# A change to a kernel

A Trainium2 kernel in Tile for eight cores. Each change is traced through the code before it is run; then its result is given, and at the end why.

## The inputs

From the reference program:

~~~python
kernel_name = 'mk_sandwich_d1_jaxref_r4_623ace'
~~~

The reference program's inputs, by name, type and shape, before any split over the cores:

~~~text
L0_attn_x: bfloat16 [2, 2048, 256]
L0_attn_ln1_g: bfloat16 [256]
L0_attn_ln1_b: bfloat16 [256]
L0_attn_ln2_g: bfloat16 [256]
L0_attn_ln2_b: bfloat16 [256]
L0_attn_time_decay: bfloat16 [256]
L0_attn_time_first: bfloat16 [256]
L0_attn_time_mix_k: bfloat16 [256]
L0_attn_time_mix_v: bfloat16 [256]
L0_attn_time_mix_r: bfloat16 [256]
L0_attn_att_Wk: bfloat16 [256, 256]
L0_attn_att_Wv: bfloat16 [256, 256]
L0_attn_att_Wr: bfloat16 [256, 256]
L0_attn_att_Wo: bfloat16 [256, 256]
L0_attn_cm_k: bfloat16 [256]
L0_attn_cm_r: bfloat16 [256]
L0_attn_ffn_Wk: bfloat16 [1024, 256]
L0_attn_ffn_Wr: bfloat16 [256, 256]
L0_attn_ffn_Wv: bfloat16 [256, 1024]
L0_ffn_ln1_g: bfloat16 [256]
L0_ffn_ln1_b: bfloat16 [256]
L0_ffn_ln2_g: bfloat16 [256]
L0_ffn_ln2_b: bfloat16 [256]
L0_ffn_Wq: bfloat16 [256, 256]
L0_ffn_Wk: bfloat16 [256, 256]
L0_ffn_Wv: bfloat16 [256, 256]
L0_ffn_Wo: bfloat16 [256, 256]
L0_ffn_Wg: bfloat16 [256, 8]
L0_ffn_W1: bfloat16 [8, 256, 1024]
L0_ffn_b1: bfloat16 [8, 1024]
L0_ffn_W2: bfloat16 [8, 1024, 256]
L0_ffn_b2: bfloat16 [8, 256]
~~~

## The kernel

This version passes the check below. Parts that the changes do not touch are left out, as marked.

~~~python
# ... lines 1 to 4 stand in the diff
HB = mybir.dt.bfloat16
FH = mybir.dt.float16
AF = mybir.ActivationFunctionType
ALU = mybir.AluOpType
AX = mybir.AxisListType
PSUM = bass.MemoryType.PSUM
EPS = 1e-5
# ... lines 12 to 17 stand in the diff
    tab = np.zeros((8, 26), np.float32)
    for pid in range(8):
        b, r = divmod(pid, 4)
        for R in range(8):
            rb, rr = divmod(R, 4)
            ok = rb == b and rr < r
            tab[pid, R] = 512.0 * (r - 1 - rr) if ok else 0.0
            tab[pid, 8 + R] = 1.0 if ok else 0.0
            tab[pid, 16 + R] = 0.0 if ok else NEG
        tab[pid, 24] = 1.0 if r else 0.0
        tab[pid, 25] = 0.0 if r else NEG
    return tab
def kernel(tc, ins, outs):
    nc = tc.nc
    out = outs[0]
    A = lambda n: ins["L0_attn_" + n]
    B = lambda n: ins["L0_ffn_" + n]
# ... lines 35 to 53 stand in the diff
        ph = (pid * 512 + 4095) & 4095
        ph2 = (pid * 512 + 4094) & 4095
# ... lines 56 to 98 stand in the diff
        def bn(pool, src, n, P=128, tag=""):
            mv = pool.tile([P, n, 2], F, name="mv" + tag)
            for i in range(n):
                st = pool.tile([P, 6], F, name="st" + tag, bufs=4)
                V.bn_stats(st[:], src(i))
                V.bn_aggr(mv[:, i, :], st[:])
            return mv
        def rstd(pool, mv, n, scale, bias, P=128, tag=""):
            r = pool.tile([P, n], F, name="rs" + tag)
            S.activation(r[:], mv[:, :, 1], AF.Ln, scale=scale, bias=bcol(bias)[:P, :])
            S.activation(r[:], r[:], AF.Exp, scale=-0.5)
            return r
        bc = {}
        def bcol(v):
            if v not in bc:
                t = cp.tile([128, 1], F, name="bc%d" % len(bc))
                V.memset(t[:], v)
                bc[v] = t
            return bc[v]
        E1 = EPS * EPS
# ... lines 119 to 157 stand in the diff
                        n = min(4, nrow - r0)
                        t = pp.tile([128, 512], HB, name="tw", bufs=2, tag="tp")
# ... lines 160 to 209 stand in the diff
            V.memset(ppx[:, :, 0:1], NEG)
            V.tensor_scalar(ppx[:, :, 1:2], kS[:, :, 0:1], hmask, hneg, op0=ALU.mult, op1=ALU.add)
            V.tensor_scalar(aax[:, :, 1:2], vS[:, :, 0:1], hmask, None, op0=ALU.mult)
            for ot in range(2):
                V.tensor_copy(bbx[:, ot, 1:2], hmask)
            e1 = ap.tile([128, 2, 511], F, name="e1")
            e2 = ap.tile([128, 2, 511], F, name="e2")
            e2v = ap.tile([128, 2, 511], F, name="e2v")
# ... lines 218 to 228 stand in the diff
            sm = ap.tile([128, 3, 2], F, name="smr")
            V.tensor_copy(sm[:], st[:, :, :, 512])
            sall = ap.tile([128, 8, 3, 2], F, name="sall")
            with tc.collective(replica_groups=ALL, shared_outs=[sall[:]], sems=1) as cc:
# ... lines 233 to 247 stand in the diff
            V.tensor_copy(b1T[:], b1p[:])
# ... lines 249 to 296 stand in the diff
            for ot in range(2):
                T.matmul(psx[0:1, :256], lhsT=rw[:, ot, 0:1], rhs=woT[:, ot, :], start=ot == 0, stop=ot == 1)
            V.tensor_add(x1h[:], psx[0:1, :256], x0h[0:1, :])
            for i in range(4):
                ps = mm()
                for ot in range(2):
                    T.matmul(ps[:, :256], lhsT=rw[:, ot, 1 + i * 128:1 + (i + 1) * 128], rhs=woT[:, ot, :], start=ot == 0, stop=ot == 1)
                V.tensor_add(x1[:, i, :], ps[:, :256], x0[:, i, :])
            mv2h = bn(ap, lambda i: x1h[:, :], 1, P=1, tag="h")
            mv2 = bn(ap, lambda i: x1[:, i, :], 4, tag="a")
            t2h = rstd(ap, mv2h, 1, 1.0, EPS, P=1, tag="h2")
            t2 = rstd(ap, mv2, 4, 1.0, EPS, tag="a2")
            z2 = ap.tile([128, 4, 256], FH, name="zz")
            z2h = ap.tile([1, 256], FH, name="z2h")
            V.tensor_scalar(z2h[:], x1h[:], mv2h[:, 0, 0:1], t2h[:], op0=ALU.subtract, op1=ALU.mult)
            for i in range(4):
                V.tensor_scalar(z2[:, i, :], x1[:, i, :], mv2[:, i, 0:1], t2[:, i:i + 1], op0=ALU.subtract, op1=ALU.mult)
            xcT = ap.tile([128, 2, 513], FH, name="xcT")
            zt = tp()
            zth = pp.tile([128, 2, 2], FH, name="sm", bufs=1)
            for ct in range(2):
                T.transpose(zth[:, ct, 0:1], z2h[:, ct * 128:(ct + 1) * 128], identh[0:1, 0:1])
                for i in range(4):
                    T.transpose(zt[:, ct, i * 128:(i + 1) * 128], z2[:, i, ct * 128:(ct + 1) * 128], identh[:])
            for ct in range(2):
# ... lines 322 to 343 stand in the diff
                for ct in range(2):
                    T.matmul(ps[:, :256], lhsT=xr2[:, ct, i * 128:(i + 1) * 128], rhs=frT[:, ct, :], start=ct == 0, stop=ct == 1)
                V.tensor_scalar(sg[:, i, :], ps[:, :256], -40.0, None, op0=ALU.max)
                S.activation(sg[:, i, :], sg[:, i, :], AF.Exp, scale=-1.0)
                S.activation(sg[:, i, :], sg[:, i, :], AF.Ln, bias=bcol(1.0)[:, :])
                S.activation(sg[:, i, :], sg[:, i, :], AF.Exp, scale=-1.0)
            x2 = ap.tile([128, 4, 256], F, name="x2")
            for i in range(4):
                ps = mm()
                for h in range(8):
                    T.matmul(ps[:, :256], lhsT=kk[:, h, i * 128:(i + 1) * 128], rhs=fvT[:, h, :], start=h == 0, stop=h == 7)
                V.tensor_mul(x2[:, i, :], ps[:, :256], sg[:, i, :])
                V.tensor_add(x2[:, i, :], x2[:, i, :], x1[:, i, :])
            mv3 = bn(ap, lambda i: x2[:, i, :], 4, tag="a")
            t3 = rstd(ap, mv3, 4, 1.0, EPS, tag="a1")
            for i in range(4):
                V.tensor_scalar(y[:, i, :], x2[:, i, :], mv3[:, i, 0:1], t3[:, i:i + 1], op0=ALU.subtract, op1=ALU.mult)
                V.tensor_add(y[:, i, :], y[:, i, :], xo[:, i, :])
            mv4 = bn(ap, lambda i: y[:, i, :], 4, tag="a")
            t4 = rstd(ap, mv4, 4, 1 + EPS, E1, tag="a2")
            t5 = rstd(ap, mv4, 4, 1.0, EPS, tag="a1")
            z4 = ap.tile([128, 4, 256], FH, name="zz")
            for i in range(4):
                V.tensor_scalar(z4[:, i, :], y[:, i, :], mv4[:, i, 0:1], t4[:, i:i + 1], op0=ALU.subtract, op1=ALU.mult)
            for i in range(4):
                G.tensor_scalar(z0[:, i, :], y[:, i, :], mv4[:, i, 0:1], t5[:, i:i + 1], op0=ALU.subtract, op1=ALU.mult)
            wkg = ap.tile([128, 2, 256], FH, name="wkg")
            for ct in range(2):
                G.tensor_scalar(wkg[:, ct, :], wk[:, ct, :], par(11, ct), 0.0, op0=ALU.mult, op1=ALU.add)
            zt = tp()
            for ct in range(2):
                for i in range(4):
                    T.transpose(zt[:, ct, i * 128:(i + 1) * 128], z4[:, i, ct * 128:(ct + 1) * 128], identh[:])
            zT = ap.tile([128, 2, 512], FH, name="zT")
            hT = ap.tile([128, 2, 512], FH, name="hT")
            for ct in range(2):
                S.copy(zT[:, ct, :], zt[:, ct, :])
# ... lines 381 to 388 stand in the diff
                for ct in range(2):
                    T.matmul(ps[:], lhsT=wkg[:, ct, hl * 128:(hl + 1) * 128], rhs=zT[:, ct, :], start=ct == 0, stop=ct == 1)
                V.tensor_copy(ks[:, hl, :], ps[:])
                S.activation(sqk[:, hl, :], ps[:], AF.Square)
            for hl in range(2):
                ps = mm()
                for ct in range(2):
                    T.matmul(ps[:], lhsT=wq[:, ct, hl * 128:(hl + 1) * 128], rhs=hT[:, ct, :], start=ct == 0, stop=ct == 1)
                V.tensor_scalar(qs[:, hl, :], ps[:], 0.25, None, op0=ALU.mult)
                S.activation(sqq[:, hl, :], ps[:], AF.Square, scale=0.25)
            for i in range(4):
                ps = mm()
                for ct in range(2):
                    T.matmul(ps[:, :256], lhsT=hT[:, ct, i * 128:(i + 1) * 128], rhs=wv[:, ct, :], start=ct == 0, stop=ct == 1)
                src = ps[:, :256].rearrange("p (h s d) -> p s h d", h=2, s=8)
                V.tensor_copy(vs[:, :, i, :].rearrange("p s (h d) -> p s h d", h=2), src)
            nk = ap.tile([8, 2], F, name="nk")
            cs = ap.tile([8, 2, 512], F, name="cs")
            csh = ap.tile([8, 2, 512], FH, name="csh")
            for hl in range(2):
                ps = mm()
                T.matmul(ps[0:8, :], lhsT=ind8t[:], rhs=sqk[:, hl, :], start=True, stop=True)
                V.reduce_sum(nk[:, hl:hl + 1], ps[0:8, :], axis=AX.X)
                V.tensor_scalar(nk[:, hl:hl + 1], nk[:, hl:hl + 1], GAMMA * GAMMA / (512.0 * 16.0), None, op0=ALU.mult)
                ps = mm()
# ... lines 414 to 440 stand in the diff
        for e in range(8):
            G.dma_start(out=w1[:, e], in_=B("W1")[e, :, :].rearrange("(n p) f -> p n f", p=128))
            G.dma_start(out=w2[:, e], in_=B("W2")[e, :, :].rearrange("(n p) d -> p n d", p=128))
        Va = wp.tile([128, 8, 4, 2, 32], FH, name="Va")
        V.memset(Va[:], 1.0)
        V.tensor_copy(Va[:, :, :, :, 0:16], Vr[:].rearrange("p r i (h d) -> p r i h d", h=2))
        onesh = wp.tile([128, 1], FH, name="onesh")
        V.memset(onesh[:], 1.0)
        of = out[:, :, :].rearrange("b t c -> (b t) c")
        def attend(bp, good):
            pools = []
            def ms(dt=F):
                return pools[-1].tile([128, 512], dt, name="ms" if dt == F else "mh", bufs=2 if len(pools) == 1 else 8, tag="ms")
            def post(rd, acc):
# ... lines 455 to 459 left out
                with tc.collective(replica_groups=ALL, shared_outs=[cl[:]], sems=1) as cc:
                    for s_ in range(2):
                        for hl in range(2):
                            o = 32 * hl + 16 * s_
                            cc.remote_dma_broadcast_einops(cl[:, s_, hl, :], ac[o:o + 16], remote_sem=cc.sems[0],
                                                           rearrange="R d S t -> S (R d) t")
                    cc.wait_inc(cc.sems[0], 64, acquire=[cl[:]])
                yield 2
                if good is not None:
                    gd = bp.tile([128, 2, 128], F, name="gd", bufs=2)
                    V.tensor_scalar(gd[:], cl[:, 1], L_LO, None, op0=ALU.is_ge)
                    V.scalar_tensor_tensor(gd[:], cl[:, 1], L_HI, gd[:], op0=ALU.is_le, op1=ALU.mult, accum_out=good[:, rd:rd + 1])
# ... lines 472 to 479 left out
                for hl in range(2):
                    T.matmul(ps[:, :256], lhsT=cn[:, hl, :], rhs=wo[:, hl, :], start=hl == 0, stop=hl == 1)
                V.tensor_add(xb[:], ps[:, :256], z0[:, rd, :])
                mv = bn(bp, lambda i: xb[:], 1, tag="e")
                yield 1
                t6 = rstd(bp, mv, 1, 1.0, EPS, tag="e")
                z5 = bp.tile([128, 256], FH, name="z5", bufs=2)
                V.tensor_scalar(z5[:], xb[:], mv[:, 0, 0:1], t6[:], op0=ALU.subtract, op1=ALU.mult)
                yield 2
                zt = ms(FH)
# ... lines 490 to 504 left out
                V.tensor_scalar(wt[:], lgs[:], srt[:, 0:1], None, op0=ALU.subtract)
                yield 1
                S.activation(wt[:], wt[:], AF.Exp)
                V.scalar_tensor_tensor(wt[:], lgs[:], srt[:, 1:2], wt[:], op0=ALU.is_ge, op1=ALU.mult, accum_out=ws[:])
                V.reciprocal(ws[:], ws[:])
                V.tensor_scalar(wt[:], wt[:], ws[:], None, op0=ALU.mult)
# ... lines 511 to 514 left out
                T.transpose(wtT[0:8, 0:128], wth[:], identh[:])
                wts = bp.tile([8, 128], FH, name="wts", bufs=2)
                V.tensor_copy(wts[:], wtT[0:8, 0:128])
                if last and good is not None:
                    with tc.collective(replica_groups=ALL, shared_outs=[goods[:]], sems=1) as cc:
                        cc.remote_dma_broadcast_einops(goods[:].rearrange("p r s -> p r s"), good[:], remote_sem=cc.sems[0], repeat="R p f -> S p R f")
                        cc.wait_inc(cc.sems[0], 16, acquire=[goods[:]])
# ... lines 522 to 524 left out
                    T.matmul(gp[0:1, 0:32], lhsT=onesh[:], rhs=gh[:], start=True, stop=True)
                    gs = bp.tile([1, 1], F, name="gs")
                    V.reduce_sum(gs[:], gp[0:1, 0:32], axis=AX.X)
                    V.tensor_scalar(flag[:], gs[:], 8 * 128 * 1024.0, None, op0=ALU.not_equal)
                yp = ms()
                T.matmul(yp[:, :256], lhsT=wts[:], rhs=b2t[:], start=True, stop=True)
# ... lines 531 to 533 left out
                for f4 in range(16):
                    ps = ms()[:].rearrange("p (k t) -> p k t", k=4)
                    for k in range(4):
                        e, f = divmod(4 * f4 + k, 8)
                        for ct in range(2):
                            T.matmul(ps[:, k, :], lhsT=w1[:, e, ct, f * 128:(f + 1) * 128], rhs=xt[:, ct, :], start=ct == 0, stop=ct == 1)
                    V.tensor_add(hp[:, 4 * f4:4 * f4 + 4, :], ps, b1T[:, 4 * f4:4 * f4 + 4].unsqueeze(2).to_broadcast([128, 4, 128]))
                    if f4 % 4:
                        yield 1
                yield 1
                order = [0, 1, 2, 3, 4, 5, 6, 7] if last else [6, 7, 0, 1, 2, 3, 4, 5]
                step = 1 if last else 2
# ... lines 546 to 552 stand in the diff
                    for f in range(8):
                        T.matmul(yp[:, :256], lhsT=h1[:, 8 * e + f, :], rhs=w2[:, e, f, :], start=f == 0, stop=f == 7)
                    V.scalar_tensor_tensor(xb[:], yp[:, :256], wt[:, e:e + 1], xb[:], op0=ALU.mult, op1=ALU.add)
                mv = bn(bp, lambda i: xb[:], 1, tag="f")
                yield 4
                t7 = rstd(bp, mv, 1, 1.0, EPS, tag="f")
                ob = bp.tile([128, 256], HB, name="ob", bufs=2)
                V.tensor_scalar(xb[:], xb[:], mv[:, 0, 0:1], t7[:], op0=ALU.subtract, op1=ALU.mult)
                V.tensor_add(ob[:], xb[:], y[:, rd, :])
                oall = bp.tile([128, 8, 256], HB, name="oall", bufs=2)
                with tc.collective(replica_groups=ALL, shared_outs=[oall[:]], sems=1) as cc:
                    cc.remote_dma_broadcast_einops(oall[:], ob[:], remote_sem=cc.sems[0], repeat="R p f -> S p R f")
                    cc.wait_inc(cc.sems[0], 16, acquire=[oall[:]])
                o4 = of.rearrange("(r i p) c -> i p r c", r=8, p=128)
                for h in range(2):
                    SY.dma_start(out=o4[rd, :, 4 * h:4 * h + 4, :], in_=oall[:, 4 * h:4 * h + 4, :])
            units = [(rd, kt, b, hl) for rd in range(4) for kt in range(16) for b in range(2) for hl in range(2)]
# ... lines 570 to 574 left out
            def av(g, pt):
                for i, (rd, kt, b, hl) in enumerate(g):
                    if (kt, b, hl) == (0, 0, 0):
                        accs[rd] = pp.tile([128, 512], F, name="acc", bufs=1)
                    j = 32 * (2 * b + hl)
                    T.matmul(accs[rd][j:j + 32, :], lhsT=Va[:, 4 * b + kt // 4, kt % 4, hl, :], rhs=pt[:, i, :],
                             start=kt == 0, stop=kt == 15)
                    if (kt, b, hl) == (15, 1, 1):
                        t_ = post(rd, accs[rd])
                        bg.append([next(t_), t_])
            with tc.tile_pool(name="tps", bufs=1, space=PSUM) as pp, tc.manual_schedule(engines={mybir.EngineType.PE, mybir.EngineType.Activation}):
                pools.append(pp)
                for n, g in enumerate(groups):
                    nb = 2 if n % 2 else 3
                    sp = pp.tile([128, nb, 512], F, name="spB" if n % 2 else "spA", bufs=1)
                    for i, (rd, kt, b, hl) in enumerate(g):
                        j = 32 * (2 * b + hl)
                        T.matmul(sp[:, i, :], lhsT=Kt[j:j + 32, 4 * b + kt // 4, (kt % 4) * 128:(kt % 4 + 1) * 128],
                                 rhs=Qt[j:j + 32, 4 * b:4 * b + 4, rd * 128:(rd + 1) * 128], start=True, stop=True)
# ... lines 594 to 606 left out
            with tc.tile_pool(name="eps", bufs=1, space=PSUM) as pp:
# ... lines 608 to 614 left out
        with tc.tile_pool(name="tp", bufs=1) as bp:
            attend(bp, good)
        bad = nc.values_load(flag[0:1, 0:1], min_val=0, max_val=1)
        with tc.If(bad != 0):
            with tc.tile_pool(name="fb", bufs=1) as fb, tc.tile_pool(name="fbs", bufs=1, space=PSUM) as fp:
# ... lines 620 to 636 left out
            with tc.tile_pool(name="tp2", bufs=1) as bp:
                attend(bp, None)
~~~

## The check

Each version is built for the chip and then run in the instruction-level simulator with its race detector on. The run must end, and the outputs must be finite and agree with the reference within bounds. A version can fail by a data race, a semaphore race, a deadlock, NaN or inf, wrong values, a read of memory that it has not written, or a refusal by the build. The simulator fills memory that was never written with NaN and refuses most reads of bytes that still belong to an earlier tile. Tile gives a tile its slot at its first write; tiles of one tag take their slots in the order in which the code first writes them, while other ready work may be reordered; a deadlock over slots is found when the kernel is built. The race detector takes semaphore waits and drains, with what follows from them, as order. Queue order serves between TensorE's matmuls and transposes, except in the row-tile case below; on another engine it does not order a compute instruction's write after an earlier compute instruction's read, whatever the distance. It also counts as data races, when nothing orders them, two engines on one PSUM bank and 32-partition quadrant, reads included; two matmuls from different row tiles of one tiling mode into one bank and quadrant; and two Pool instructions in which different Q7 cores both read or both write the same 16 partitions, the cores being counted from each operand's start partition. A wait on an engine's compute instruction covers its earlier compute instructions. Most reads of SBUF or PSUM bytes last written under another tensor's name are refused, padding included.

## Change 1, to the kernel above

~~~diff
--- before.py
+++ after.py
@@ -1,4 +1,6 @@
 import contextlib
+import math
+import ml_dtypes
 import numpy as np
 from concourse import bass, mybir
 F = mybir.dt.float32
@@ -12,6 +14,7 @@
 GAMMA = 3.4
 L_LO, L_HI = 1e-28, 1e30
 NEG = -1e38
+LS, LS_LN = 2.0 ** -40, -40 * math.log(2.0)
 def input_shard_spec():
     return {}
 def _tables():
@@ -35,19 +38,28 @@
     ALL = [list(range(8))]
     V, S, G, T, SY = nc.vector, nc.scalar, nc.gpsimd, nc.tensor, nc.sync
     pid = SY.partition_id()
-    S.preload_act_table_set("natural_log_exp_and_others")
     c_tab = nc.inline_tensor(_tables(), name="c_tab")
     eye = np.eye(128, dtype=np.float32)
-    c_eyeh = nc.inline_tensor(eye.astype(np.float16), name="c_eyeh")
+    c_eyeb = nc.inline_tensor(eye.astype(ml_dtypes.bfloat16), name="c_eyeb")
     c_iota = nc.inline_tensor(np.arange(513, dtype=np.float32)[None], name="c_iota")
-    ind8 = np.zeros((128, 8), np.float32)
+    ind8 = np.zeros((128, 8), ml_dtypes.bfloat16)
     ind8[np.arange(128), np.arange(128) // 16] = 1.0
     c_ind8 = nc.inline_tensor(ind8, name="c_ind8")
-    c_perm = nc.inline_tensor(np.array([[0, 1], [1, 0]], np.float16), name="c_perm")
+    c_perm = nc.inline_tensor(np.array([[0, 1], [1, 0]], ml_dtypes.bfloat16), name="c_perm")
     with tc.tile_pool(name="cp", bufs=1) as cp, contextlib.ExitStack() as _stk:
         astk = contextlib.ExitStack()
         ap = astk.enter_context(tc.tile_pool(name="ap", bufs=1))
         xf = A("x")[:, :, :].rearrange("b t c -> (b t) c")
+        def wload(name, src, eng, rows, pool=cp):
+            t = pool.tile([128, rows // 128, src.shape[1]], HB, name=name)
+            eng.dma_start(out=t[:], in_=src[:, :].rearrange("(n p) c -> p n c", p=128))
+            return t
+        identb = cp.tile([128, 128], HB, name="identb")
+        S.dma_start(out=identb[:], in_=c_eyeb[:, :])
+        wk_r = wload("wk_r", A("att_Wk"), S, 256, ap)
+        wv_r = wload("wv_r", A("att_Wv"), S, 256, ap)
+        wr_r = wload("wr_r", A("att_Wr"), S, 256, ap)
+        S.preload_act_table_set("natural_log_exp_and_others")
         xo = cp.tile([128, 4, 256], HB, name="xo")
         xh = cp.tile([2, 256], HB, name="xh")
         SY.dma_start(out=xo[:], in_=xf[bass.ds(pid * 512, 512), :].rearrange("(n p) c -> p n c", p=128))
@@ -56,43 +68,36 @@
         SY.dma_start(out=xh[0:1, :], in_=xf[bass.ds(ph, 1), :])
         SY.dma_start(out=xh[1:2, :], in_=xf[bass.ds(ph2, 1), :])
         tab = cp.tile([128, 26], F, name="tab")
+        perm = cp.tile([2, 2], HB, name="perm")
+        SY.dma_start(out=perm[:], in_=c_perm[:, :])
         SY.dma_start(out=tab[:], in_=c_tab[bass.ds(pid, 1), :].to_broadcast([128, 26]))
-        identh = cp.tile([128, 128], FH, name="identh")
-        S.dma_start(out=identh[:], in_=c_eyeh[:, :])
-        identb = cp.tile([128, 128], HB, name="identb")
-        V.tensor_copy(identb[:], identh[:])
-        prow = cp.tile([15, 256], HB, name="prow")
+        prow = cp.tile([7, 256], HB, name="prow")
+        prow2 = cp.tile([8, 256], HB, name="prow2")
         names = [A("ln1_g"), A("ln1_b"), A("time_mix_k"), A("time_mix_v"), A("time_mix_r"), A("time_decay"),
                  A("time_first"), A("ln2_g"), A("ln2_b"), A("cm_k"), A("cm_r"), B("ln1_g"), B("ln1_b"),
                  B("ln2_g"), B("ln2_b")]
         for i, n in enumerate(names):
-            (S, G)[i % 2].dma_start(out=prow[i:i + 1, :], in_=n[:].unsqueeze(0))
-        perm = cp.tile([2, 2], FH, name="perm")
-        S.dma_start(out=perm[:], in_=c_perm[:, :])
-        def wload(name, src, eng, rows, pool=cp):
-            t = pool.tile([128, rows // 128, src.shape[1]], HB, name=name)
-            eng.dma_start(out=t[:], in_=src[:, :].rearrange("(n p) c -> p n c", p=128))
-            return t
-        wk_r = wload("wk_r", A("att_Wk"), S, 256, ap)
-        wv_r = wload("wv_r", A("att_Wv"), S, 256, ap)
-        wr_r = wload("wr_r", A("att_Wr"), S, 256, ap)
-        wo_r = wload("wo_r", A("att_Wo"), G, 256, ap)
-        fk_r = wload("fk_r", A("ffn_Wk"), G, 1024, ap)
-        fr_r = wload("fr_r", A("ffn_Wr"), G, 256, ap)
-        fv_r = wload("fv_r", A("ffn_Wv"), G, 256, ap)
+            if i < 7:
+                G.dma_start(out=prow[i:i + 1, :], in_=n[:].unsqueeze(0))
+            else:
+                SY.dma_start(out=prow2[i - 7:i - 6, :], in_=n[:].unsqueeze(0))
         iota = ap.tile([128, 513], F, name="iota")
-        S.dma_start(out=iota[:], in_=c_iota[:, :].to_broadcast([128, 513]))
-        ind8t = cp.tile([128, 8], F, name="ind8t")
-        S.dma_start(out=ind8t[:], in_=c_ind8[:, :])
-        wq = wload("wq", B("Wq"), G, 256)
-        wk = wload("wk", B("Wk"), G, 256)
-        wv = wload("wv", B("Wv"), G, 256)
-        wo = wload("wo", B("Wo"), G, 256)
-        wg = wload("wg", B("Wg"), G, 256)
+        SY.dma_start(out=iota[:], in_=c_iota[:, :].to_broadcast([128, 513]))
+        wo_r = wload("wo_r", A("att_Wo"), SY, 256, ap)
+        fk_r = wload("fk_r", A("ffn_Wk"), SY, 1024, ap)
+        fr_r = wload("fr_r", A("ffn_Wr"), SY, 256, ap)
+        fv_r = wload("fv_r", A("ffn_Wv"), SY, 256, ap)
+        ind8t = cp.tile([128, 8], HB, name="ind8t")
+        SY.dma_start(out=ind8t[:], in_=c_ind8[:, :])
+        wk = wload("wk", B("Wk"), SY, 256)
+        wq = wload("wq", B("Wq"), SY, 256)
+        wv = wload("wv", B("Wv"), SY, 256)
+        wo = wload("wo", B("Wo"), SY, 256)
+        wg = wload("wg", B("Wg"), SY, 256)
         b1r = cp.tile([64, 128], HB, name="b1r")
-        G.dma_start(out=b1r[:], in_=B("b1")[:, :].rearrange("e (n f) -> (e n) f", f=128))
+        SY.dma_start(out=b1r[:], in_=B("b1")[:, :].rearrange("e (n f) -> (e n) f", f=128))
         b2t = cp.tile([8, 256], HB, name="b2t")
-        G.dma_start(out=b2t[:], in_=B("b2")[:, :])
+        SY.dma_start(out=b2t[:], in_=B("b2")[:, :])
         y = cp.tile([128, 4, 256], F, name="y")
         z0 = cp.tile([128, 4, 256], F, name="z0")
         hmask, hneg = tab[:, 24:25], tab[:, 25:26]
@@ -119,39 +124,68 @@
         bcol(E1)
         bcol(EPS)
         bcol(1.0)
+        bcol(LS)
+        bcol(LS_LN)
+        onesb = cp.tile([128, 128], HB, name="onesb")
+        V.memset(onesb[:], 1.0)
+        wz = ap.tile([128, 512], HB, name="wz")
+        V.memset(wz[:], 0.0)
         bcol(1e-12)
         with astk, tc.tile_pool(name="aps", bufs=1, space=PSUM) as pp:
             def tp():
                 return pp.tile([128, 2, 512], FH, name="tp", bufs=2)
             def mm():
-                return pp.tile([128, 512], F, name="mm", bufs=5)
+                return pp.tile([128, 512], F, name="mm", bufs=4)
+            identh = cp.tile([128, 128], FH, name="identh")
+            mv = bn(ap, lambda i: xo[:, i, :], 4, tag="a")
+            s2 = rstd(ap, mv, 4, 1 + EPS, E1, tag="a2")
             mvh = bn(ap, lambda i: xh[:, :], 1, P=2, tag="h")
-            mv = bn(ap, lambda i: xo[:, i, :], 4, tag="a")
             s2h = rstd(ap, mvh, 1, 1 + EPS, E1, P=2, tag="h2")
-            s2 = rstd(ap, mv, 4, 1 + EPS, E1, tag="a2")
+            s1 = rstd(ap, mv, 4, 1.0, EPS, tag="a1")
             s1h = rstd(ap, mvh, 1, 1.0, EPS, P=2, tag="h1")
-            s1 = rstd(ap, mv, 4, 1.0, EPS, tag="a1")
-            zz = ap.tile([128, 4, 256], FH, name="zz")
-            zh = ap.tile([2, 256], FH, name="zh")
-            for i in range(4):
-                V.tensor_scalar(zz[:, i, :], xo[:, i, :], mv[:, i, 0:1], s2[:, i:i + 1], op0=ALU.subtract, op1=ALU.mult)
-            V.tensor_scalar(zh[:], xh[:], mvh[:, 0, 0:1], s2h[:], op0=ALU.subtract, op1=ALU.mult)
-            x0 = ap.tile([128, 4, 256], F, name="x0")
-            x0h = ap.tile([2, 256], F, name="x0h")
-            for i in range(4):
-                G.tensor_scalar(x0[:, i, :], xo[:, i, :], mv[:, i, 0:1], s1[:, i:i + 1], op0=ALU.subtract, op1=ALU.mult)
-            G.tensor_scalar(x0h[:], xh[:], mvh[:, 0, 0:1], s1h[:], op0=ALU.subtract, op1=ALU.mult)
+            def parts(mvx, sx, n, P, tag):
+                nm = ap.tile([P, n], F, name="nm" + tag)
+                V.scalar_tensor_tensor(nm[:], mvx[:, :, 0], -1.0, sx[:], op0=ALU.mult, op1=ALU.mult)
+                res = []
+                for q, src in enumerate((sx, nm)):
+                    hb = ap.tile([P, n], HB, name="hb%d%s" % (q, tag))
+                    lo = ap.tile([P, n], F, name="lo%d%s" % (q, tag))
+                    V.tensor_copy(hb[:], src[:])
+                    V.tensor_sub(lo[:], src[:], hb[:])
+                    res += [src, lo]
+                return res
+            pk = parts(mv, s2, 4, 128, "a")
+            pkh = parts(mvh, s2h, 1, 2, "h")
+            dg = ap.tile([128, 4, 4, 128], HB, name="dg")
+            for i in range(4):
+                for q in range(4):
+                    V.tensor_scalar(dg[:, i, q, :], identb[:], pk[q][:, i:i + 1], None, op0=ALU.mult)
+            dgh = ap.tile([2, 4, 2], HB, name="dgh")
+            for q in range(4):
+                V.tensor_scalar(dgh[:, q, :], perm[:], pkh[q][:, 0:1], None, op0=ALU.mult)
             ptp = pp.tile([128, 2, 16], HB, name="sm", bufs=1)
             for ct in range(2):
-                T.transpose(ptp[:, ct, 0:15], prow[:, ct * 128:(ct + 1) * 128], identb[:15, :15])
+                T.transpose(ptp[:, ct, 0:7], prow[:, ct * 128:(ct + 1) * 128], identb[:7, :7])
             pT = cp.tile([128, 2, 16], F, name="pT")
-            V.tensor_copy(pT[:, :, 0:15], ptp[:, :, 0:15])
-            par = lambda i, ct: pT[:, ct, i:i + 1]
-            om = cp.tile([128, 2, 3], F, name="om")
-            V.tensor_scalar(om[:], pT[:, :, 2:5], -1.0, 1.0, op0=ALU.mult, op1=ALU.add)
+            pT2 = cp.tile([128, 2, 8], F, name="pT2")
+            V.tensor_copy(pT[:, :, 0:7], ptp[:, :, 0:7])
+            par = lambda i, ct: pT[:, ct, i:i + 1] if i < 7 else pT2[:, ct, i - 7:i - 6]
             wdec = cp.tile([128, 2], F, name="wdec")
             S.activation(wdec[:], pT[:, :, 5], AF.Exp)
             V.tensor_scalar(wdec[:], wdec[:], -1.0, None, op0=ALU.mult)
+            C1, C2 = 25.0, 55.0
+            uc = cp.tile([128, 2], F, name="uc")
+            V.tensor_scalar(uc[:], pT[:, :, 6], C1, None, op0=ALU.add)
+            zps = [mm(), mm()]
+            zph = pp.tile([128, 2, 2], F, name="sm", bufs=1)
+            for ct in range(2):
+                cs_ = slice(ct * 128, (ct + 1) * 128)
+                for i in range(4):
+                    for q in range(4):
+                        T.matmul(zps[ct][:, i * 128:(i + 1) * 128], lhsT=xo[:, i, cs_] if q < 2 else onesb[:], rhs=dg[:, i, q, :],
+                                 start=q == 0, stop=q == 3)
+                for q in range(4):
+                    T.matmul(zph[:, ct, :], lhsT=xh[:, cs_] if q < 2 else onesb[0:2, :], rhs=dgh[:, q, :], start=q == 0, stop=q == 3)
             def wT(dst_fn, src, nrow, ncol):
                 for ct in range(ncol):
                     for r0 in range(0, nrow, 4):
@@ -160,50 +194,52 @@
                         for r in range(n):
                             T.transpose(t[:, r * 128:(r + 1) * 128], src[:, r0 + r, ct * 128:(ct + 1) * 128], identb[:])
                         dst_fn(ct, r0 * 128, n * 128, t)
-            wcur = ap.tile([128, 3, 2, 256], FH, name="wcur")
-            wprv = ap.tile([128, 3, 2, 256], FH, name="wprv")
+            wT3 = ap.tile([128, 3, 2, 256], HB, name="wT3")
             for j, wr_ in enumerate((wk_r, wv_r, wr_r)):
-                def f(ct, o, n, t, j=j):
-                    S.activation(wcur[:, j, ct, :], t[:, :256], AF.Copy, scale=par(2 + j, ct))
-                    V.tensor_scalar(wprv[:, j, ct, :], t[:, :256], om[:, ct, j:j + 1], None, op0=ALU.mult)
-                wT(f, wr_, 2, 2)
-            xaT = ap.tile([128, 2, 514], FH, name="xaT")
-            zt = tp()
-            for ct in range(2):
-                for i in range(4):
-                    T.transpose(zt[:, ct, i * 128:(i + 1) * 128], zz[:, i, ct * 128:(ct + 1) * 128], identh[:])
-            zth = pp.tile([128, 2, 2], FH, name="sm", bufs=1)
-            for ct in range(2):
-                T.transpose(zth[:, ct, :], zh[:, ct * 128:(ct + 1) * 128], perm[:])
-            for ct in range(2):
-                V.tensor_scalar(xaT[:, ct, 0:2], zth[:, ct, :], par(0, ct), par(1, ct), op0=ALU.mult, op1=ALU.add)
+                wT(lambda ct, o, n, t, j=j: S.copy(wT3[:, j, ct, :], t[:, :256]), wr_, 2, 2)
+            xaT = ap.tile([128, 2, 514], F, name="xaT")
+            for ct in range(2):
+                V.tensor_scalar(xaT[:, ct, 0:2], zph[:, ct, :], par(0, ct), par(1, ct), op0=ALU.mult, op1=ALU.add)
             V.tensor_scalar(xaT[:, :, 0:2], xaT[:, :, 0:2], hmask, None, op0=ALU.mult)
-            for ct in range(2):
-                V.tensor_scalar(xaT[:, ct, 2:514], zt[:, ct, :], par(0, ct), par(1, ct), op0=ALU.mult, op1=ALU.add)
+            S.activation(xaT[:, 0, 2:514], zps[0][:], AF.Identity, scale=par(0, 0), bias=par(1, 0))
+            V.tensor_scalar(xaT[:, 1, 2:514], zps[1][:], par(0, 1), par(1, 1), op0=ALU.mult, op1=ALU.add)
+            df = ap.tile([128, 2, 513], F, name="df")
+            x32 = ap.tile([128, 2, 2, 513], F, name="x32")
+            xhi = ap.tile([128, 3, 2, 513], FH, name="xhi")
+            xlo = ap.tile([128, 2, 2, 513], FH, name="xlo")
+            for ct in range(2):
+                V.tensor_sub(df[:, ct], xaT[:, ct, 1:514], xaT[:, ct, 0:513])
+                V.scalar_tensor_tensor(x32[:, 0, ct], df[:, ct], par(2, ct), xaT[:, ct, 0:513], op0=ALU.mult, op1=ALU.add)
+                S.copy(xhi[:, 0, ct], x32[:, 0, ct])
+                V.tensor_sub(xlo[:, 0, ct], x32[:, 0, ct], xhi[:, 0, ct])
+            for ct in range(2):
+                V.scalar_tensor_tensor(xhi[:, 1, ct], df[:, ct], par(3, ct), xaT[:, ct, 0:513], op0=ALU.mult, op1=ALU.add)
+            for ct in range(2):
+                G.tensor_scalar(x32[:, 1, ct], df[:, ct], par(4, ct), 0.0, op0=ALU.mult, op1=ALU.add)
+                G.tensor_add(x32[:, 1, ct], x32[:, 1, ct], xaT[:, ct, 0:513])
+                S.copy(xhi[:, 2, ct], x32[:, 1, ct])
+                G.tensor_sub(xlo[:, 1, ct], x32[:, 1, ct], xhi[:, 2, ct])
             kS = ap.tile([128, 2, 513], F, name="kS")
             vS = ap.tile([128, 2, 513], F, name="vS")
             er = ap.tile([128, 2, 513], F, name="er")
             psh = pp.tile([128, 6], F, name="sm", bufs=1)
-            for j in range(3):
+            for j, dst in ((0, kS), (1, vS), (2, er)):
+                srcs = [(ct, t) for ct in range(2) for t in ([xhi[:, j, ct]] + ([xlo[:, j // 2, ct]] if j != 1 else []))]
                 for ot in range(2):
                     os_ = slice(ot * 128, (ot + 1) * 128)
                     ps = mm()
-                    for ct in range(2):
-                        T.matmul(ps[:], lhsT=wcur[:, j, ct, os_], rhs=xaT[:, ct, 2:514], start=ct == 0, stop=False)
-                        T.matmul(ps[:], lhsT=wprv[:, j, ct, os_], rhs=xaT[:, ct, 1:513], start=False, stop=ct == 1)
+                    for n, (ct, t) in enumerate(srcs):
+                        T.matmul(ps[:], lhsT=wT3[:, j, ct, os_], rhs=t[:, 1:513], start=n == 0, stop=n == len(srcs) - 1)
                     c = j * 2 + ot
-                    for ct in range(2):
-                        T.matmul(psh[:, c:c + 1], lhsT=wcur[:, j, ct, os_], rhs=xaT[:, ct, 1:2], start=ct == 0, stop=False)
-                        T.matmul(psh[:, c:c + 1], lhsT=wprv[:, j, ct, os_], rhs=xaT[:, ct, 0:1], start=False, stop=ct == 1)
-                    if j == 0:
-                        S.copy(kS[:, ot, 1:513], ps[:])
-                    elif j == 1:
-                        S.copy(vS[:, ot, 1:513], ps[:])
-                    else:
-                        V.tensor_scalar(er[:, ot, 1:513], ps[:], -40.0, None, op0=ALU.max)
-            V.tensor_copy(kS[:, :, 0], psh[:, 0:2])
-            V.tensor_copy(vS[:, :, 0], psh[:, 2:4])
-            V.tensor_scalar(er[:, :, 0], psh[:, 4:6], -40.0, None, op0=ALU.max)
+                    for n, (ct, t) in enumerate(srcs):
+                        T.matmul(psh[:, c:c + 1], lhsT=wT3[:, j, ct, os_], rhs=t[:, 0:1], start=n == 0, stop=n == len(srcs) - 1)
+                    S.copy(dst[:, ot, 1:513], ps[:])
+                V.tensor_copy(dst[:, :, 0], psh[:, 2 * j:2 * j + 2])
+            for ot in range(2):
+                G.tensor_scalar(er[:, ot], er[:, ot], 3e38, -40.0, op0=ALU.min, op1=ALU.max)
+            wps = pp.tile([128, 512], F, name="wps", bufs=1)
+            for _ in range(30):
+                T.matmul(wps[:], lhsT=wz[:, 0:128], rhs=wz[:], start=True, stop=True)
             st = ap.tile([128, 3, 2, 513], F, name="st")
             aax, bbx, ppx = st[:, 0], st[:, 1], st[:, 2]
             V.memset(st[:, 0:2, :, 0:1], 0.0)
@@ -218,11 +254,11 @@
             for ot in range(2):
                 V.tensor_tensor_scan(ppx[:, ot, 2:513], wdec[:, ot:ot + 1].to_broadcast([128, 511]), kS[:, ot, 1:512],
                                      ppx[:, ot, 1:2], op0=ALU.add, op1=ALU.max)
+                V.tensor_sub(e2[:, ot, :], kS[:, ot, 1:512], ppx[:, ot, 2:513])
+                S.activation(e2[:, ot, :], e2[:, ot, :], AF.Exp)
                 V.scalar_tensor_tensor(e1[:, ot, :], ppx[:, ot, 1:512], wdec[:, ot:ot + 1], ppx[:, ot, 2:513],
                                        op0=ALU.add, op1=ALU.subtract)
                 S.activation(e1[:, ot, :], e1[:, ot, :], AF.Exp)
-                V.tensor_sub(e2[:, ot, :], kS[:, ot, 1:512], ppx[:, ot, 2:513])
-                S.activation(e2[:, ot, :], e2[:, ot, :], AF.Exp)
                 G.tensor_mul(e2v[:, ot, :], e2[:, ot, :], vS[:, ot, 1:512])
                 V.tensor_tensor_scan(bbx[:, ot, 2:513], e1[:, ot, :], e2[:, ot, :], bbx[:, ot, 1:2], op0=ALU.mult, op1=ALU.add)
                 V.tensor_tensor_scan(aax[:, ot, 2:513], e1[:, ot, :], e2v[:, ot, :], aax[:, ot, 1:2], op0=ALU.mult, op1=ALU.add)
@@ -233,15 +269,52 @@
                 cc.remote_dma_broadcast_einops(sall[:].rearrange("p r s o -> p r (s o)"), sm[:].rearrange("p s o -> p (s o)"),
                                                remote_sem=cc.sems[0], repeat="R p f -> S p R f")
                 cc.wait_inc(cc.sems[0], 16, acquire=[sall[:]])
-            ku = ap.tile([128, 2, 513], F, name="ku")
-            for ot in range(2):
-                V.tensor_scalar(ku[:, ot, :], kS[:, ot, :], par(6, ot), None, op0=ALU.add)
             m1 = ap.tile([128, 2, 513], F, name="m1")
-            V.tensor_max(m1[:], ku[:], ppx[:])
+            E2 = ap.tile([128, 2, 513], F, name="E2")
+            qd, n1, d1, E = df, x32[:, 0], x32[:, 1], E2
+            for ot in range(2):
+                V.scalar_tensor_tensor(m1[:, ot], ppx[:, ot], uc[:, ot:ot + 1], kS[:, ot], op0=ALU.subtract, op1=ALU.max)
+                V.scalar_tensor_tensor(E2[:, ot], ppx[:, ot], par(6, ot), m1[:, ot], op0=ALU.subtract, op1=ALU.subtract)
+                S.activation(E2[:, ot], E2[:, ot], AF.Exp)
             S.activation(er[:], er[:], AF.Exp, scale=-1.0)
+            S.activation(er[:], er[:], AF.Ln, bias=bcol(1.0)[:, :])
+            for ot in range(2):
+                V.tensor_mul(n1[:, ot], aax[:, ot], E2[:, ot])
+                G.tensor_add(n1[:, ot], n1[:, ot], vS[:, ot])
+                V.tensor_mul(d1[:, ot], bbx[:, ot], E2[:, ot])
+                V.scalar_tensor_tensor(qd[:, ot], iota[:], wdec[:, ot:ot + 1], m1[:, ot], op0=ALU.mult, op1=ALU.subtract)
             cw = ap.tile([128, 2, 8], F, name="cw")
             for ot in range(2):
                 V.scalar_tensor_tensor(cw[:, ot, :], tab[:, 0:8], wdec[:, ot:ot + 1], tab[:, 16:24], op0=ALU.mult, op1=ALU.add)
+            pall = ap.tile([128, 2, 8], F, name="pall")
+            V.tensor_add(pall[:], cw[:], sall[:, :, 2, :].rearrange("p r o -> p o r"))
+            pm = ap.tile([128, 2], F, name="pm")
+            V.reduce_max(pm[:], pall[:], axis=AX.X)
+            V.tensor_sub(pall[:], pall[:], pm[:].unsqueeze(2).to_broadcast([128, 2, 8]))
+            V.tensor_sub(pm[:], pm[:], pT[:, :, 6])
+            S.activation(pall[:], pall[:], AF.Exp)
+            for ot in range(2):
+                V.tensor_scalar(E[:, ot], qd[:, ot], pm[:, ot:ot + 1], C2, op0=ALU.add, op1=ALU.min)
+                S.activation(E[:, ot], E[:, ot], AF.Exp)
+            ab = ap.tile([128, 2, 2], F, name="ab")
+            V.tensor_mul(pall[:], pall[:], tab[:, 8:16].unsqueeze(1).to_broadcast([128, 2, 8]))
+            for s_ in range(2):
+                abx = ap.tile([128, 2, 8], F, name="abx", bufs=2)
+                V.tensor_mul(abx[:], pall[:], sall[:, :, s_, :].rearrange("p r o -> p o r"))
+                V.reduce_sum(ab[:, s_, :], abx[:], axis=AX.X)
+            rw = ap.tile([128, 2, 513], FH, name="rw")
+            for ot in range(2):
+                V.scalar_tensor_tensor(d1[:, ot], E[:, ot], ab[:, 1, ot:ot + 1], d1[:, ot], op0=ALU.mult, op1=ALU.add)
+                S.activation(d1[:, ot], d1[:, ot], AF.Ln, scale=LS, bias=bcol(LS)[:, :])
+                V.scalar_tensor_tensor(n1[:, ot], E[:, ot], ab[:, 0, ot:ot + 1], n1[:, ot], op0=ALU.mult, op1=ALU.add)
+                V.tensor_add(d1[:, ot], d1[:, ot], er[:, ot])
+                S.activation(d1[:, ot], d1[:, ot], AF.Exp, scale=-1.0, bias=bcol(LS_LN)[:, :])
+                V.tensor_mul(rw[:, ot], n1[:, ot], d1[:, ot])
+            ptp2 = pp.tile([128, 2, 8], HB, name="sm", bufs=1)
+            for ct in range(2):
+                T.transpose(ptp2[:, ct, :], prow2[:, ct * 128:(ct + 1) * 128], identb[:8, :8])
+            V.tensor_copy(pT2[:], ptp2[:])
+            V.tensor_copy(identh[:], identb[:])
             b1p = pp.tile([128, 64], HB, name="tw", bufs=2, tag="tp")
             T.transpose(b1p[:], b1r[:], identb[:64, :64])
             b1T = cp.tile([128, 64], F, name="b1T")
@@ -249,48 +322,24 @@
             woT = ap.tile([128, 2, 256], HB, name="woT")
             wT(lambda ct, o, n, t: S.copy(woT[:, ct, o:o + n], t[:, :n]), wo_r, 2, 2)
             fkT = ap.tile([128, 2, 1024], HB, name="fkT")
-            wT(lambda ct, o, n, t: S.copy(fkT[:, ct, o:o + n], t[:, :n]), fk_r, 8, 2)
+            wT(lambda ct, o, n, t: S.mul(fkT[:, ct, o:o + n], t[:, :n], 0.0625), fk_r, 8, 2)
             frT = ap.tile([128, 2, 256], HB, name="frT")
             wT(lambda ct, o, n, t: S.copy(frT[:, ct, o:o + n], t[:, :n]), fr_r, 2, 2)
             fvT = ap.tile([128, 8, 256], HB, name="fvT")
-            wT(lambda ct, o, n, t: S.copy(fvT[:, ct, o:o + n], t[:, :n]), fv_r, 2, 8)
-            pall = ap.tile([128, 2, 8], F, name="pall")
-            V.tensor_add(pall[:], cw[:], sall[:, :, 2, :].rearrange("p r o -> p o r"))
-            pm = ap.tile([128, 2], F, name="pm")
-            V.reduce_max(pm[:], pall[:], axis=AX.X)
-            V.tensor_sub(pall[:], pall[:], pm[:].unsqueeze(2).to_broadcast([128, 2, 8]))
-            S.activation(pall[:], pall[:], AF.Exp)
-            ab = ap.tile([128, 2, 2], F, name="ab")
-            V.tensor_mul(pall[:], pall[:], tab[:, 8:16].unsqueeze(1).to_broadcast([128, 2, 8]))
-            for s_ in range(2):
-                abx = ap.tile([128, 2, 8], F, name="abx", bufs=2)
-                V.tensor_mul(abx[:], pall[:], sall[:, :, s_, :].rearrange("p r o -> p o r"))
-                V.reduce_sum(ab[:, s_, :], abx[:], axis=AX.X)
-            D = ap.tile([128, 2, 513], F, name="D")
-            for ot in range(2):
-                V.tensor_scalar(D[:, ot, :], iota[:], wdec[:, ot:ot + 1], pm[:, ot:ot + 1], op0=ALU.mult, op1=ALU.add)
-            rw = ap.tile([128, 2, 513], FH, name="rw")
-            X = ap.tile([128, 3, 2, 513], F, name="X")
-            num = ap.tile([128, 2, 513], F, name="num")
-            den = ap.tile([128, 2, 513], F, name="den")
-            for ot in range(2):
-                V.tensor_max(m1[:, ot], m1[:, ot], D[:, ot])
-                V.tensor_sub(X[:, 0, ot], ppx[:, ot], m1[:, ot])
-                V.tensor_sub(X[:, 1, ot], D[:, ot], m1[:, ot])
-                G.tensor_sub(X[:, 2, ot], ku[:, ot], m1[:, ot])
-                for s_ in range(3):
-                    S.activation(X[:, s_, ot], X[:, s_, ot], AF.Exp)
-                V.tensor_mul(den[:, ot], bbx[:, ot], X[:, 0, ot])
-                V.scalar_tensor_tensor(den[:, ot], X[:, 1, ot], ab[:, 1, ot:ot + 1], den[:, ot], op0=ALU.mult, op1=ALU.add)
-                V.tensor_add(den[:, ot], den[:, ot], X[:, 2, ot])
-                V.scalar_tensor_tensor(den[:, ot], er[:, ot], 1.0, den[:, ot], op0=ALU.add, op1=ALU.mult)
-                S.activation(den[:, ot], den[:, ot], AF.Ln)
-                S.activation(den[:, ot], den[:, ot], AF.Exp, scale=-1.0)
-                G.tensor_mul(X[:, 2, ot], X[:, 2, ot], vS[:, ot])
-                V.tensor_mul(num[:, ot], aax[:, ot], X[:, 0, ot])
-                V.scalar_tensor_tensor(num[:, ot], X[:, 1, ot], ab[:, 0, ot:ot + 1], num[:, ot], op0=ALU.mult, op1=ALU.add)
-                V.tensor_add(num[:, ot], num[:, ot], X[:, 2, ot])
-                V.tensor_mul(rw[:, ot], num[:, ot], den[:, ot])
+            wT(lambda ct, o, n, t: S.mul(fvT[:, ct, o:o + n], t[:, :n], 256.0), fv_r, 2, 8)
+            x0 = ap.tile([128, 4, 256], F, name="x0")
+            x0h = ap.tile([2, 256], F, name="x0h")
+            nm1 = ap.tile([128, 4], F, name="nm1")
+            nm1h = ap.tile([2, 1], F, name="nm1h")
+            V.scalar_tensor_tensor(nm1[:], mv[:, :, 0], -1.0, s1[:], op0=ALU.mult, op1=ALU.mult)
+            V.scalar_tensor_tensor(nm1h[:], mvh[:, :, 0], -1.0, s1h[:], op0=ALU.mult, op1=ALU.mult)
+            for i in range(4):
+                G.tensor_scalar(x0[:, i, :], xo[:, i, :], s1[:, i:i + 1], nm1[:, i:i + 1], op0=ALU.mult, op1=ALU.add)
+            G.tensor_scalar(x0h[:], xh[:], s1h[:], nm1h[:], op0=ALU.mult, op1=ALU.add)
+            Kt = cp.tile([128, 8, 512], FH, name="Kt")
+            Qt = cp.tile([128, 8, 512], FH, name="Qt")
+            tc.keep_in_program_order(G.memset(Kt[:], -1.0))
+            tc.keep_in_program_order(G.memset(Qt[:], 0.0))
             x1 = ap.tile([128, 4, 256], F, name="x1")
             x1h = ap.tile([1, 256], F, name="x1h")
             psx = mm()
@@ -322,22 +371,25 @@
                 V.tensor_scalar(xcT[:, ct, 0:1], zth[:, ct, 0:1], par(7, ct), par(8, ct), op0=ALU.mult, op1=ALU.add)
                 V.tensor_scalar(xcT[:, ct, 1:513], zt[:, ct, :], par(7, ct), par(8, ct), op0=ALU.mult, op1=ALU.add)
             V.tensor_scalar(xcT[:, :, 0:1], xcT[:, :, 0:1], hmask, None, op0=ALU.mult)
-            df = ap.tile([128, 2, 512], FH, name="df")
+            df2 = ap.tile([128, 2, 512], FH, name="df2")
             xk2 = ap.tile([128, 2, 512], FH, name="xk2")
             xr2 = ap.tile([128, 2, 512], FH, name="xr2")
             for ct in range(2):
-                V.tensor_sub(df[:, ct], xcT[:, ct, 1:513], xcT[:, ct, 0:512])
-                V.scalar_tensor_tensor(xk2[:, ct], df[:, ct], par(9, ct), xcT[:, ct, 0:512], op0=ALU.mult, op1=ALU.add)
-            for ct in range(2):
-                V.scalar_tensor_tensor(xr2[:, ct], df[:, ct], par(10, ct), xcT[:, ct, 0:512], op0=ALU.mult, op1=ALU.add)
-            kk = ap.tile([128, 8, 512], HB, name="kk")
+                V.tensor_sub(df2[:, ct], xcT[:, ct, 1:513], xcT[:, ct, 0:512])
+                V.scalar_tensor_tensor(xk2[:, ct], df2[:, ct], par(9, ct), xcT[:, ct, 0:512], op0=ALU.mult, op1=ALU.add)
+            for ct in range(2):
+                V.scalar_tensor_tensor(xr2[:, ct], df2[:, ct], par(10, ct), xcT[:, ct, 0:512], op0=ALU.mult, op1=ALU.add)
+            kk = ap.tile([128, 8, 512], FH, name="kk")
             for h in range(8):
                 ps = mm()
                 for ct in range(2):
                     T.matmul(ps[:], lhsT=fkT[:, ct, h * 128:(h + 1) * 128], rhs=xk2[:, ct, :], start=ct == 0, stop=ct == 1)
-                rl = ap.tile([128, 512], FH, name="rl", bufs=3)
+                rl = ap.tile([128, 512], F, name="rl", bufs=3)
                 S.activation(rl[:], ps[:], AF.Relu)
-                V.tensor_mul(kk[:, h, :], rl[:], rl[:])
+                if h % 2:
+                    S.activation(kk[:, h, :], rl[:], AF.Square)
+                else:
+                    V.tensor_mul(kk[:, h, :], rl[:], ps[:])
             sg = ap.tile([128, 4, 256], F, name="sg")
             for i in range(4):
                 ps = mm()
@@ -381,8 +433,8 @@
                 V.tensor_scalar(hT[:, ct, :], zt[:, ct, :], par(11, ct), par(12, ct), op0=ALU.mult, op1=ALU.add)
             ks = ap.tile([128, 2, 512], FH, name="ks")
             qs = ap.tile([128, 2, 512], FH, name="qs")
-            sqk = ap.tile([128, 2, 512], F, name="sqk")
-            sqq = ap.tile([128, 2, 512], F, name="sqq")
+            sqk = ap.tile([128, 2, 512], HB, name="sqk")
+            sqq = ap.tile([128, 2, 512], HB, name="sqq")
             vs = ap.tile([128, 8, 4, 32], FH, name="vs")
             for hl in range(2):
                 ps = mm()
@@ -414,27 +466,21 @@
                 T.matmul(ps[0:8, :], lhsT=ind8t[:], rhs=sqq[:, hl, :], start=True, stop=True)
                 S.activation(cs[:, hl, :], ps[0:8, :], AF.Ln, scale=nk[:, hl:hl + 1], bias=bcol(1e-12)[0:8, :])
                 S.activation(csh[:, hl, :], cs[:, hl, :], AF.Exp, scale=0.5)
-            Kt = cp.tile([128, 8, 512], FH, name="Kt")
-            Qt = cp.tile([128, 8, 512], FH, name="Qt")
             Vr = cp.tile([128, 8, 4, 32], FH, name="Vr")
-            G.memset(Kt[:], -1.0)
-            G.memset(Qt[:], 0.0)
             with tc.collective(replica_groups=ALL, shared_outs=[Kt[:], Qt[:], Vr[:]], sems=3) as cc:
-                for hl in range(2):
-                    cc.remote_dma_broadcast_einops(Kt[32 * hl:32 * hl + 16], ks[:, hl, :], remote_sem=cc.sems[0],
-                                                   rearrange="R (S d) t -> S d R t", sizes=dict(d=16))
-                for hl in range(2):
-                    cc.remote_dma_broadcast_einops(Qt[32 * hl:32 * hl + 16], qs[:, hl, :], remote_sem=cc.sems[1],
-                                                   rearrange="R (S d) t -> S d R t", sizes=dict(d=16))
+                def send(dst, row, n, src, sem):
+                    for hl in range(2):
+                        for base in (0, 64):
+                            o = base + 32 * hl + row
+                            cc.remote_dma_broadcast_einops(dst[o:o + n], src[:, hl, :], remote_sem=cc.sems[sem],
+                                                           rearrange="R (S d) t -> S d R t", sizes=dict(d=n))
+                send(Kt, 0, 16, ks, 0)
+                send(Qt, 0, 16, qs, 1)
+                send(Qt, 16, 1, csh, 1)
                 cc.remote_dma_broadcast_einops(Vr[:], vs[:], remote_sem=cc.sems[2], rearrange="R p S i c -> S p R i c")
-                for hl in range(2):
-                    cc.remote_dma_broadcast_einops(Qt[32 * hl + 16:32 * hl + 17], csh[:, hl, :], remote_sem=cc.sems[1],
-                                                   rearrange="R (S d) t -> S d R t", sizes=dict(d=1))
-                cc.wait_inc(cc.sems[0], 32, acquire=[Kt[:]])
-                cc.wait_inc(cc.sems[1], 64, acquire=[Qt[:]])
+                cc.wait_inc(cc.sems[0], 64, acquire=[Kt[:]])
+                cc.wait_inc(cc.sems[1], 128, acquire=[Qt[:]])
                 cc.wait_inc(cc.sems[2], 16, acquire=[Vr[:]])
-            SY.dma_start(out=Kt[64:128, 4:8, :], in_=Kt[0:64, 4:8, :])
-            S.dma_start(out=Qt[64:128, 4:8, :], in_=Qt[0:64, 4:8, :])
         wp = _stk.enter_context(tc.tile_pool(name="wp", bufs=1))
         w1 = wp.tile([128, 8, 2, 1024], HB, name="w1")
         w2 = wp.tile([128, 8, 8, 256], HB, name="w2")
@@ -546,7 +592,7 @@
                 for o in range(0, 8, step):
                     o = 8 * order[o]
                     S.activation(h1[:, o:o + 8 * step, :], hp[:, o:o + 8 * step, :], AF.Gelu_apprx_tanh)
-                S.preload_act_table_set("natural_log_exp_and_others")
+                tc.keep_in_program_order(S.preload_act_table_set("natural_log_exp_and_others"))
                 yield 1
                 for e in order:
                     yp = ms()
~~~

### Trace

1. Hunks in order.
 - Imports and `LS, LS_LN`.
 - Constants become bf16 (`c_eyeb`, `ind8`, `perm`); loads move to the S and SY queues; `prow` splits into `prow` [7] and `prow2` [8].
 - Setup: `bcol(LS)`, `bcol(LS_LN)`, `onesb`, `wz`; `mm` drops from 5 slots to 4.
 - The first normalise-and-transpose becomes matmuls with `dg`, `dgh` into `zps`, `zph`; `pT2` is added.
 - The time mix is formed in fp32 as `xhi` + `xlo`; `wT3` replaces `wcur`/`wprv`; thirty `wps` matmuls are added.
 - The scan's exponentials are reordered. The output is rebuilt with `uc`, `E2`, `qd`, `E`. `x0` and the `Kt`/`Qt` memsets move.
 - Channel mix: `df2`, `kk` fp16, `rl` fp32, weights scaled by 1/16 and 256. `sqk`/`sqq` become bf16.
 - Gather: bases 0 and 64, waits of 64 and 128, local copies removed. The table preload is pinned.

2. PSUM space. `tp` has two slots of 2 × 512 × 2 B = one bank each. `mm` has 4, `sm` 1, `wps` 1: eight banks, and there are eight.

3. Do the slots of `sm` (one buffer) lock? First writes run `ptp`, `zph`, `psh`, `ptp2`, `zth`. `ptp` frees at `V.tensor_copy(pT[:, :, 0:7], ...)`, `zph` at the `xaT[:, ct, 0:2]` writes, `psh` at the third `V.tensor_copy(dst[:, :, 0], ...)`, `ptp2` at the `pT2` copy. None of those reads needs a later `sm` tile. For `mm`, `zps` takes two slots, freed by the two `xaT[..., 2:514]` writes; the six projection tiles each free at `S.copy(dst...)`. No cycle.

4. Is any parameter read before it is written? `par(i)` with i ≥ 7 reads `pT2`, written just after `rw`. The printed reads before it use indices 0 to 6. The first `par(7, ct)` is in `xcT`, after the copy. `identh` is copied from `identb` before the `z2` transposes; the old `zz` transposes that read it sooner are gone. The 7-wide transpose zeroes element 7 of its row, which nobody reads.

5. Normalisation by matmul, i=0, ct=0. `res` is [s, s_lo, nm, nm_lo], and writing bf16 `dg` rounds s to the same `hb` that `lo` was taken against. q=0 and q=1 add xo·s; q=2 and q=3 add ones·diag(nm), so column t gains −mean·s. Start is on q=0, stop on q=3. i=3 writes columns 384:512; its start clears the bank's bits, not the data, and the earlier columns are already complete. `zph` with `perm` gives column 0 = row 1 (token −2) and column 1 = row 0 (token −1), as `xaT` wants. All operands are bf16 in SBUF.

6. Mix. Position i of `df` is `xaT[i+1]-xaT[i]`; adding mix·df to `xaT[i]` gives the right blend over 513 positions. `xlo[:, j // 2]` gives 0 for j=0 and 1 for j=2; j=1 uses only `xhi`. With j=0 `srcs` has four entries, start at n=0 and stop at n=3; with j=1 two. `t[:, 1:513]` is 512 columns, one bank. `psh` groups occupy columns 0 to 5 one after another, so no open group loses bits. Pool touches only SBUF here: `x32`, `df`, `pT`, `xaT`, `xhi`, `xlo`, and `er` after the copies.

7. Does dropping the third exponential change values? m1 = max(ppx−u−25, kS). If kS wins, v's coefficient e^(kS−m1) is exactly 1. Otherwise E2 = e^25 and using 1 instead of something smaller errs by about 1e-11 of the local weight. E is capped at e^55, which is e^30 above the local side's largest factor; the cap does not show. With no eligible peer, `pm` is near −1e38, E is 0, and `ab` is 0 through the 0/1 table. Column 0 has ppx = −1e38, so E2 = 0. No infinity meets a zero.

8. Logs. d1 can reach about e^55·1000 = 1e27, times 2^-40 about 1e15; with d1 = 0 the argument is 2^-40, still positive. The exponent is −(ln(LS(d1+1)) + ln(1+e^-r)) + ln LS, giving 1/((d1+1)(1+e^-r)). r is clamped at −40. Underflow goes to zero, where the true value is about zero too.

9. Do the aliases `qd`=`df`, `n1`,`d1`=`x32`, `E`=`E2` get overwritten early? `x32` is last read by the `xlo` subtractions, before `n1`; `E2` is last read by the two products, before `E`. They keep one tensor name, so the write-after-read edges are Tile's to track and to wait on.

10. Channel mix: (x/16)² · 256 restores relu². `V.tensor_mul(kk, rl, ps)` has a single PSUM input, and `rl` comes after ScalarE's read of that bank, so the two readers are ordered. Odd h uses Square on `rl` alone. `sqk` in bf16 only sets the softmax shift, which cancels.

11. Gather. `send(Kt, 0, 16, ks, 0)` makes 2 × 2 broadcasts: 4 × 16 = 64, the wait. Semaphore 1 gets Qt's 4 and csh's 4: 8 × 16 = 128, the wait. Semaphore 2 is one, 16. Could a remote write precede a core's own memset? Both tiles are in `shared_outs` and the memsets are ahead of the collective in the code. The last base is o = 64+32+16 = 112 for `csh`. Attention reads j = 0..96, all covered by memset plus sends; the removed copies filled rows 64:128 from the same data.

12. SBUF, since it is close. With 32-byte rounding: raw weights, `iota`, `wz` 16416; statistics and splits 768; `dg`, `dgh`, `wT3` 7200; `xaT`, `df`, `x32`, `xhi`, `xlo` 26784; `kS`, `vS`, `er`, `st`, scans 36992; `smr` to `rw` 10880; transposed weights 10240; `x0`, `x1` and halos 10304; `zz` to `rl` 25120; `sg` to `csh` 29728. `ap` is 174432. `cp` is about 36800, chiefly `Kt`, `Qt`, `Vr` 18432, `y`, `z0` 8192, weights 4096. The total is about 211.3 KB against about 208 KiB. It fits by some 1.6 KB; flag-like tiles in lines left out add little.

13. The thirty `wps` matmuls write a bank nobody reads, from zeroed `wz`; queue order serves among them. The pinned preload and memsets add ordering only, and nothing earlier on those queues depends on them.

14. Weighing. No printed line breaks. The riskiest new access is the early memset of `Kt`/`Qt` against remote sends, closed by `shared_outs=[Kt[:], Qt[:], Vr[:]]` with waits that sum exactly. The thin SBUF margin and unseen lines using the old 15-column `pT` are the remaining risks. The forecast is a pass.

Verdict before the run: it passes the check (chance of passing: 73 in 100).

### Result

The version passed the check.

## Why change 1 passed

A near version deadlocked:

~~~text
concourse.bass_interp.DeadlockException: Deadlock detected!
Tile sm_295 (needed by I-296, InstMatmult from kernel.py::174) is waiting for a slot of tag 'sm' (without tag= or offset=, a tile's tag is its name) of pool 'aps' (bufs=1); all of that tag's slots are held by sm_254.
If the tiles on a line above must be live at the same time, raise bufs= for their tag or give some of them another tag.
Core 0, ins I-297, InstMatmult from kernel.py::174 deadlocked waiting for instruction I-296, InstMatmult from kernel.py::174 to start in instruction I-297
[cut]
~~~

From that version to this one (the hunks that bear on the fault; 4 others are left out):

~~~diff
--- before.py
+++ after.py
@@ -160,14 +164,4 @@
             for q in range(4):
                 V.tensor_scalar(dgh[:, q, :], perm[:], pkh[q][:, 0:1], None, op0=ALU.mult)
-            zps = [mm(), mm()]
-            zph = pp.tile([128, 2, 2], F, name="sm", bufs=1)
-            for ct in range(2):
-                cs_ = slice(ct * 128, (ct + 1) * 128)
-                for i in range(4):
-                    for q in range(4):
-                        T.matmul(zps[ct][:, i * 128:(i + 1) * 128], lhsT=xo[:, i, cs_] if q < 2 else onesb[:], rhs=dg[:, i, q, :],
-                                 start=q == 0, stop=q == 3)
-                for q in range(4):
-                    T.matmul(zph[:, ct, :], lhsT=xh[:, cs_] if q < 2 else onesb[0:2, :], rhs=dgh[:, q, :], start=q == 0, stop=q == 3)
             ptp = pp.tile([128, 2, 16], HB, name="sm", bufs=1)
             for ct in range(2):
@@ -183,4 +177,14 @@
             uc = cp.tile([128, 2], F, name="uc")
             V.tensor_scalar(uc[:], pT[:, :, 6], C1, None, op0=ALU.add)
+            zps = [mm(), mm()]
+            zph = pp.tile([128, 2, 2], F, name="sm", bufs=1)
+            for ct in range(2):
+                cs_ = slice(ct * 128, (ct + 1) * 128)
+                for i in range(4):
+                    for q in range(4):
+                        T.matmul(zps[ct][:, i * 128:(i + 1) * 128], lhsT=xo[:, i, cs_] if q < 2 else onesb[:], rhs=dg[:, i, q, :],
+                                 start=q == 0, stop=q == 3)
+                for q in range(4):
+                    T.matmul(zph[:, ct, :], lhsT=xh[:, cs_] if q < 2 else onesb[0:2, :], rhs=dgh[:, q, :], start=q == 0, stop=q == 3)
             def wT(dst_fn, src, nrow, ncol):
                 for ct in range(ncol):
~~~

The single-buffer tag `sm` is where this could most easily have broken. Two tiles meet there: `ptp` and `zph`.

`zph` is released by `V.tensor_scalar(xaT[:, ct, 0:2], zph[:, ct, :], par(0, ct), par(1, ct), ...)`. `par(0, ct)` reads `pT`, and `pT` is filled from `ptp` by `V.tensor_copy(pT[:, :, 0:7], ptp[:, :, 0:7])`. So `ptp` must take the slot first.

The near version writes `zph` first. Its release then needs `pT`, `pT` needs `ptp`, and `ptp` needs the slot that `zph` holds: a cycle. The message prints `sm_295` waiting for tag `sm` while `sm_254` holds it. Counting from the hunk header, line 174 of the near version is the `T.transpose` into `ptp`, so `sm_295` is `ptp` and I-296 and I-297 are its two transposes, which the message prints as matmuls. The only `sm` tile written before it is `zph`, so `sm_254` is `zph`.

This version writes `zps` and `zph` after the `pT` copy. `ptp` is then released without waiting on `zph`, and each later `sm` tile waits for a reader that needs nothing from that later tile. The deciding rule, that tiles of one tag get slots in the order of their first writes, comes from the check's description; the message shows its result. Tile found the cycle while building, so no program existed.

On a chip. No chip run of this version is shown, and a pass in the simulator leaves that open.

The trace in hindsight. The forecast was right. Step 3 decided it: it runs the `sm` tiles in first-write order and finds that none of the releasing reads "needs a later `sm` tile", exactly the property the near version lacks. It does not spell out that the `xaT` writes need `pT` from `ptp`.

Step 12, "It fits by some 1.6 KB": its own figures give 174432 + 36800 = 211232, which is about 1,600 bytes under about 212,800. Step 1, "loads move to the S and SY queues", is not true of all loads: the seven rows of `prow` load on G. The counts in steps 2, 6 and 11 hold on recount: eight banks, four and two sources, waits of 64 and 128, base 112.

The pass settles the space doubt and the doubt about lines using the old 15-column `pT`; steps 12 and 14 rested on left-out lines there.

To carry over. When a change puts two tiles of a one-buffer tag close together, check that the reader that releases the first tile needs nothing computed from the second, following helpers such as `par` back to the tile that fills them.
